# A change to a kernel

A Trainium2 kernel in raw Bass. Each change is traced through the code before it is run; then its result is given, and at the end why.

## The inputs

From the reference program:

~~~python
kernel_name = 'mk_prb_d1_jaxref_r8_15db8b'
_drawn_inputs = setup_inputs
def setup_inputs(seed: int=0):
    np.random.seed(seed)
    _w = jnp.asarray
    def _L0_attn_setup():
        import jax, jax.numpy as jnp
        import numpy as np
        B, S, D, H = (4, 256, 128, 16)
        DK = D // H
        def apply_rope(x, pos, inv_freq):
            sincos = pos[:, :, None].astype(jnp.float32) * inv_freq
            sin = jnp.repeat(jnp.sin(sincos), 2, axis=-1)[:, None]
            cos = jnp.repeat(jnp.cos(sincos), 2, axis=-1)[:, None]
            x_rot = jnp.stack([-x[..., 1::2], x[..., ::2]], axis=-1).reshape(x.shape)
            return x * cos + x_rot * sin
        key = jax.random.key(seed)
        ks = jax.random.split(key, 5)
        scale = 1.0 / np.sqrt(D)
        x = jax.random.normal(ks[0], (B, S, D), dtype=jnp.float32)
        W_q = jax.random.normal(ks[1], (D, D), dtype=jnp.float32) * scale
        W_k = jax.random.normal(ks[2], (D, D), dtype=jnp.float32) * scale
        W_v = jax.random.normal(ks[3], (D, D), dtype=jnp.float32) * scale
        W_o = jax.random.normal(ks[4], (D, D), dtype=jnp.float32) * scale
        return {'x': x, 'W_q': W_q, 'W_k': W_k, 'W_v': W_v, 'W_o': W_o}
    _L0_attn_in = _L0_attn_setup()
    def _L0_ffn_setup():
        import jax, jax.numpy as jnp
        import numpy as np
        E, K, D, F = (8, 2, 128, 512)
        EPS = 1e-06
        B, S = (2, 128)
        key = jax.random.key(seed)
        ks = jax.random.split(key, 6)
        s_in = 1.0 / np.sqrt(D)
        s_mid = 1.0 / np.sqrt(F)
        return {'x': jax.random.normal(ks[0], (B, S, D), dtype=jnp.float32), 'Wg': jax.random.normal(ks[1], (D, E), dtype=jnp.float32) * s_in, 'gamma': jnp.ones((E, D), dtype=jnp.float32), 'beta': jnp.zeros((E, D), dtype=jnp.float32), 'W1': jax.random.normal(ks[2], (E, D, F), dtype=jnp.float32) * s_in, 'b1': jnp.zeros((E, F), dtype=jnp.float32), 'W2': jax.random.normal(ks[3], (E, F, D), dtype=jnp.float32) * s_mid, 'b2': jnp.zeros((E, D), dtype=jnp.float32)}
    _L0_ffn_in = _L0_ffn_setup()
    _d = {'L0_attn_x': _L0_attn_in['x'], 'L0_attn_W_q': _L0_attn_in['W_q'], 'L0_attn_W_k': _L0_attn_in['W_k'], 'L0_attn_W_v': _L0_attn_in['W_v'], 'L0_attn_W_o': _L0_attn_in['W_o'], 'L0_ffn_Wg': _L0_ffn_in['Wg'], 'L0_ffn_gamma': _L0_ffn_in['gamma'], 'L0_ffn_beta': _L0_ffn_in['beta'], 'L0_ffn_W1': _L0_ffn_in['W1'], 'L0_ffn_b1': _L0_ffn_in['b1'], 'L0_ffn_W2': _L0_ffn_in['W2'], 'L0_ffn_b2': _L0_ffn_in['b2']}
    _x0 = _d['L0_attn_x']
    _d['L0_attn_x'] = jax.random.normal(jax.random.fold_in(jax.random.key(seed), 1), (4, 1024, 128), dtype=_x0.dtype)
    del _x0
    return _d
def setup_inputs(seed=0):
    import zlib
    import numpy as np
    out = dict(_drawn_inputs(seed))
    spreads = {'L0_ffn_gamma': (1.0, 0.2),
     'L0_ffn_beta': (0.0, 0.316),
     'L0_ffn_b1': (0.0, 0.319),
     'L0_ffn_b2': (0.0, 0.1)}
    factors = {}
    for name, (base, spread) in spreads.items():
        noise = np.random.default_rng([zlib.crc32(name.encode()), seed]).standard_normal(out[name].shape)
        drawn = base * np.exp(spread * noise) if base else spread * noise
        out[name] = jnp.asarray(drawn.astype(out[name].dtype))
    for name, factor in factors.items():
        out[name] = (out[name] * factor).astype(out[name].dtype)
    return out
~~~

## The kernel

This version passes the check below. Parts that the changes do not touch are left out, as marked.

~~~python
import math
from contextlib import ExitStack
import numpy as np
import concourse.bass as bass
from concourse import mybir
F32 = mybir.dt.float32
F32R = mybir.dt.float32r
BF16 = mybir.dt.bfloat16
F16 = mybir.dt.float16
I32 = mybir.dt.int32
U32 = mybir.dt.uint32
ALU = mybir.AluOpType
ACT = mybir.ActivationFunctionType
AX = mybir.AxisListType
P = 128
B, S, D = 4, 1024, 128
H, DK = 16, 8
E, F = 8, 512
T = B * S // P
TB = S // P
CH = 512
KB = S // P
FC = F // P
VW = DK + 1
QUADS = H // 4 * B
PER_QUAD = 2 * KB
PER_BATCH = 4 * PER_QUAD
STEPS = B * PER_BATCH
# ... lines 29 to 35 left out
SLOT_TILES = 71
TILE_BUFFERS = 4
# ... lines 38 to 42 left out
W_LEN = F + F + FC + 2 + D
W2_AT, B1_AT, GA_AT, BE_AT, B2_AT = F, 2 * F, 2 * F + FC, 2 * F + FC + 1, 2 * F + FC + 2
REST = W_LEN - F
WEIGHT_BUFFERS = 4
# ... lines 47 to 50 left out
MOMENTS_AT = {1: 2, 2: 3}
VALUE_TILES = ((0, 3), (3, 6), (6, 8))
TURN_AT = {6 + 5 * k + h: (1 + k, h) for k in range(B - 1) for h in range(2)}
# ... lines 54 to 64 stand in the diff
PROJECT_AT[STEPS - 4] = (B - 1, 0)
NORM_AT = {PER_BATCH * b - 8: b for b in range(1, B)}
FLAG_AT = {PER_BATCH * b - 4: b for b in range(1, B)}
TAKEN = [n for at in (PLAIN_AT, NORM_AT, FLAG_AT, PROJECT_AT) for n in at]
SIDE = []
FFN_FROM, FFN_TO = 42, 240
# ... lines 71 to 95 stand in the diff
def bank_uses():
    count, use = [0, 0], {}
    def take(k, *piece):
        count[k] += 1
        use[piece] = count[k]
# ... lines 101 to 116 left out
        for piece in pieces:
# ... lines 118 to 122 left out
USE = bank_uses()
def score_homes():
    home, need, spare, order = [], [], {}, [0, 1]
    last = {0: -1, 1: -1, 2: -1}
    for n in range(STEPS):
        if n == 2:
            order = [2] + order
        for u in range(2):
# ... lines 131 to 134 left out
            need.append(last[pair] + 1)
            last[pair] = 2 * n + u
        if n - 1 in BOTH:
            spare[n - 1] = order[0]
            SPARE_NEED[n - 1] = last[order[0]] + 1
    return home, need, spare
SPARE_NEED = {}
HOME, NEED, SPARE = score_homes()
def build(nc, x_d, wq_d, wk_d, wv_d, wo_d, wg_d, gamma_d, beta_d, w1_d, b1_d, w2_d, b2_d, cos_d, sin_d, const_d,
          out_d):
    ctx = ExitStack()
    with ctx:
        def sb(name, shape, dt=F32):
            return ctx.enter_context(nc.sbuf_tensor(name, shape, dt))
# ... lines 149 to 154 stand in the diff
        xnT = sb("xnT", [P, T * P])
        v9 = sb("v9", [P, B, KB, H, VW])
        ring = sb("ring", [P, UNITS, 2, CH])
# ... lines 158 to 166 left out
        y_in = [home[:, k * 2 * TB * D:(k + 1) * 2 * TB * D] for home in (xn_flat, w_flat) for k in range(2)]
# ... lines 168 to 170 left out
        tile_at, named_at = 2 * GROUP * P, 2 * GROUP * (P + SLOT_TILES)
        tile_mark = [marks[:, tile_at + k * GROUP * SLOT_TILES:tile_at + (k + 1) * GROUP * SLOT_TILES]
                     .rearrange("p (i c j) -> p i c j", j=2, c=SLOT_TILES) for k in range(2)]
        named = [marks[:, named_at + k * 2 * GROUP * SLOT_TILES:named_at + (k + 1) * 2 * GROUP * SLOT_TILES]
                 .rearrange("p (i v c j) -> p i v c j", v=2, j=2, c=SLOT_TILES) for k in range(2)]
        places_at = named_at + 4 * GROUP * SLOT_TILES
        all_places = marks[:, places_at:places_at + 2 * P].rearrange("p (c j) -> p c j", j=2)
        all_tiles = marks[:, places_at + 2 * P:places_at + 2 * (P + SLOT_TILES)].rearrange("p (c j) -> p c j", j=2)
        w_tile = [xn_flat[:, k * W_LEN:(k + 1) * W_LEN] for k in range(WEIGHT_BUFFERS - 1)] + [sb("w_last", [P, W_LEN])]
        work = sb("work", [P, 18 * P])
        xt = [work[:, k * P:(k + 1) * P] for k in range(TILE_BUFFERS)]
# ... lines 182 to 187 stand in the diff
        totals, not_first = (work[:, k * T * E:(k + 1) * T * E] for k in (7, 8))
        turned = [sb(f"turned{k}", [P, CH]) for k in range(4)]
        rotated = [sb(f"rotated{k}", [P, CH]) for k in range(3)]
        cos, sin = sb("cos", [P, S]), sb("sin", [P, S])
        const = sb("const", [P, 5 * P + 2 * T])
        ident, not_before = const[:, 0:P], const[:, P:2 * P]
        head_row = const[:, 2 * P:2 * P + 2 * H]
        iota_e, iota_t = const[:, 3 * P:3 * P + E], const[:, 3 * P + E:3 * P + E + SLOT_TILES + 2]
        row_name, iota_p = const[:, 4 * P - 1:4 * P], const[:, 4 * P:5 * P]
        pick_name = const[:, 5 * P:5 * P + 2 * T]
        wr = sb("wr", [P, 4, D])
        wT = sb("wT", [P, 4, D])
# ... lines 200 to 240 left out
        sc = [ctx.enter_context(nc.psum_tensor(f"sc{k}", [P, 2 * CH], F32)) for k in range(3)]
        acc = ctx.enter_context(nc.psum_tensor("acc", [P, CH], F32))
        aside_bank = ctx.enter_context(nc.psum_tensor("aside_bank", [P, CH], F32))
        second_acc, bank = sc[2][:, 0:CH], [aside_bank[:, :], sc[2][:, CH:2 * CH]]
        x_in = [sem(f"x_in{b}") for b in range(B)]
        const_in, wqk_in, wv_in, wo_in, gate_in, rope_in, rows_in, exp_in = (
            sem(n) for n in ("const_in", "wqk_in", "wv_in", "wo_in", "gate_in", "rope_in", "rows_in", "exp_in"))
        dve, xh_scale, ones_ok = (sem(n) for n in ("dve", "xh_scale", "ones_ok"))
        pool_step = sem("pool_step")
        w_sq_ok, w_sum_ok, gain_ok = (sem(n) for n in ("w_sq_ok", "w_sum_ok", "gain_ok"))
        rope_rot = sem("rope_rot")
        mom_ok, rstd_ok, low_dve = sem("mom_ok"), sem("rstd_ok"), sem("low_dve")
        xn_dve, xn_pool, xh_ok = (sem(n) for n in ("xn_dve", "xn_pool", "xh_ok"))
        v_one, shift_zero, xh_out, ws_ok = (sem(n) for n in ("v_one", "shift_zero", "xh_out", "ws_ok"))
        halves_ok, mark_ok, token_ok, indices_ok = (sem(n) for n in ("halves_ok", "mark_ok", "token_ok", "indices_ok"))
        not_first_ok = sem("not_first_ok")
        wqk_tr, wv_tr, wT_ok, wvg_ok, wo_sorted = (sem(n) for n in ("wqk_tr", "wv_tr", "wT_ok", "wvg_ok", "wo_sorted"))
        proj, rope_out, high_ok, low_ok = (sem(n) for n in ("proj", "rope_out", "high_ok", "low_ok"))
        v_act, v_ok = (sem(n) for n in ("v_act", "v_ok"))
        bank_full = [sem(f"bank_full{k}") for k in range(2)]
        bank_taken = [sem(f"bank_taken{k}") for k in range(2)]
        sine_ok, sum_ok, sq_ok, flag_ok, table_in, head_ok = (
            sem(n) for n in ("sine_ok", "sum_ok", "sq_ok", "flag_ok", "table_in", "head_ok"))
        first_in, later_q_in = sem("first_in"), sem("later_q_in")
        stack_in = [sem(f"stack_in{k}") for k in range(2)]
        s_mm, e_ok, pv_mm, acc_out, oT_ok = (sem(n) for n in ("s_mm", "e_ok", "pv_mm", "acc_out", "oT_ok"))
        gap_ok, gate_exp, pick_ok, slot_ok, owner_ok = (sem(n) for n in ("gap_ok", "gate_exp", "pick_ok", "slot_ok",
                                                                         "owner_ok"))
        base_ok, merged, out_ok = (sem(n) for n in ("base_ok", "merged", "out_ok"))
# ... lines 270 to 275 stand in the diff
            [sem(f"{n}{b}") for b in range(B)] for n in
            ("m_wide", "m_mm", "m_red", "m_tr", "m_chain", "m_split", "m_in"))
        block = ctx.enter_context(nc.Block())
        def wait(eng, s, value):
            if value > 0:
# ... lines 281 to 293 stand in the diff
            return range(PER_BATCH * b - 1, PER_BATCH * (b + 1) - 1)
        def load_side(eng, q, cols, landed, s, copies):
            g = q % 4
            for c in copies:
                part = c // 2 if s == 0 else c % 2
                eng.dma_start(stack[q % 2][s][c:P:COPIES, cols], hl[32 * g:32 * g + 32, s, part, cols]
                              ).then_inc(landed, 16)
        @block.sync
        def _(sp):
            sp.dma_start(x[:, 0:TB, :], x_d[0].rearrange("(p t) d -> p t d", t=TB)).then_inc(x_in[0], 16)
            sp.dma_start(wr[:, 2, :], wv_d).then_inc(wv_in, 16)
            sp.dma_start(wvg[:, D:D + E], wg_d).then_inc(gate_in, 16)
# ... lines 306 to 324 left out
            for e in range(E):
                sp.dma_start(w_rest[:, e, W2_AT - F:W2_AT].rearrange("p (c d) -> p c d", c=FC),
                             w2_d[e].rearrange("(c p) d -> p c d", p=P)).then_inc(exp_in, 16)
                sp.dma_start(w_rest[:, e, B2_AT - F:B2_AT - F + D], b2_d[e:e + 1, :].to_broadcast([P, D])).then_inc(exp_in, 16)
            def weights(t):
                e = sp.value_load(owner[0:1, t:t + 1], min_val=0, max_val=E - 1)
                if t >= WEIGHT_BUFFERS:
                    rows_are_out(sp, t - WEIGHT_BUFFERS)
                k = t % WEIGHT_BUFFERS
                sp.dma_start(w_tile[k][:, 0:F], w1_d[bass.ds(e, 1), :, :].rearrange("o p f -> (o p) f")
# ... lines 335 to 340 stand in the diff
                for k in range(TILE_BUFFERS):
                    sp.wait_ge(y_out[k], 16 * len(range(k, SLOT_TILES, TILE_BUFFERS)))
# ... lines 343 to 353 left out
            for b in range(B):
                sp.wait_ge(flag_ok, b + 1)
                fast = sp.value_load(flag[0:1, b:b + 1], min_val=0, max_val=1)
                for n in body_steps(b):
                    q, step = (n + 1) // PER_QUAD, (n + 1) % PER_QUAD
                    if step == 0:
                        with sp.If(fast == 0):
                            store_max(q)
                    if step == (2 if (q + 1) % 4 else 8) and 1 <= q < QUADS - 1:
# ... lines 363 to 369 left out
                                         xn[:, TB * later:TB * (later + 1), :]).then_inc(xh_out, 16)
                    if n == TOKENS_AT:
# ... lines 372 to 379 stand in the diff
                        load_outputs()
            for b in range(B):
                sp.wait_ge(merged, b + 1)
                for h in range(2):
                    t = TB * b + 4 * h
                    sp.wait_ge(bank_taken[0], USE["out", b, h])
# ... lines 386 to 389 left out
        def _(pool):
# ... lines 391 to 398 left out
            def rsqrt_of(src, dst, ts, eps, done):
                after(nc.gpsimd.tensor_scalar(small[:, 9, ts], src, eps, None, ALU.add))
                nc.gpsimd.tensor_tensor(small[:, dst, ts], small[:, 9, ts], small[:, 10, ts], ALU.pow).then_inc(done, 1)
# ... lines 402 to 404 left out
            def normed(t):
                nc.gpsimd.tensor_scalar(xn[:, t, :], x[:, t, :], small[:, 6, t:t + 1], small[:, 8, t:t + 1],
                                        ALU.mult, ALU.add).then_inc(xn_pool, 1)
# ... lines 408 to 441 left out
            for t in range(T):
                if t % 4 == 0:
                    b, h = t // TB, t // 4 % 2
                    pool.wait_ge(bank_taken[1 if t == 4 else 0], USE["turn", b, h])
# ... lines 446 to 452 left out
            def split(b, r):
# ... lines 454 to 456 left out
                nc.gpsimd.tensor_tensor(turned[r][:, :], turned[r][:, :], rotated[r % 3][:, :], ALU.add).then_inc(sum_ok, 1)
# ... lines 458 to 462 left out
                nc.gpsimd.tensor_tensor(hl[:, s, 1, at], turned[r][:, :], hl[:, s, 0, at], ALU.subtract
                                        ).then_inc(low_ok, 1)
# ... lines 465 to 472 stand in the diff
                if t == TILE_BUFFERS:
                    pool.wait_ge(ws_ok, 1)
                if TILE_BUFFERS <= t < TILE_BUFFERS + T // 4:
                    for base in range(4 * (t - TILE_BUFFERS), 4 * (t - TILE_BUFFERS) + 4):
                        nc.gpsimd.tensor_scalar(x[:, base, :], x[:, base, :], small[:, 13, base:base + 1],
                                                small[:, 14, base:base + 1], ALU.mult, ALU.add).then_inc(base_ok, 1)
                if t >= SCATTER_LAG:
                    done = t - SCATTER_LAG
                    rows_are_out(pool, done)
                    pool.indirect_dma_start(out=y_d[:, :], in_=ys[done % TILE_BUFFERS], in_offset=None,
                                            out_offset=bass.IndirectOffsetOnAxis(ap=token[:, 1, done:done + 1], axis=0)
                                            ).then_inc(y_out[done % TILE_BUFFERS], 16)
                for piece, split_round in SPLIT_ROUND.items():
                    if t == split_round:
                        split(*piece)
        @block.tensor
# ... lines 489 to 496 stand in the diff
            pe.wait_ge(ones_ok, 1)
            warm(WARM[0])
            pe.wait_ge(const_in, 16)
            pe.wait_ge(wqk_in, 32)
            for k in range(2):
                last = nc.tensor.transpose(acc[:, k * D:(k + 1) * D], wr[:, k, :], ident)
            last.then_inc(wqk_tr, 1)
            pe.wait_ge(wv_in, 16)
            nc.tensor.transpose(second_acc[:, 0:D], wr[:, 2, :], ident).then_inc(wv_tr, 1)
            def turn(b, h):
# ... lines 507 to 511 left out
                last.then_inc(bank_full[k], 1)
            def turn_first():
                for u in range(4):
# ... lines 515 to 517 left out
                    if u % 2:
                        last.then_inc(bank_full[k], 1)
            def xnT_is_there(b, h):
                pe.wait_ge(bank_taken[1 if (b, h) == (0, 1) else 0], USE["turn", b, h])
            def values_of(k, tiles):
# ... lines 523 to 525 left out
                last.then_inc(bank_full[k], 1)
# ... lines 527 to 538 left out
            def plain(b, r):
                c, s = ROPE_ORDER[r]
                enter_bank(0, "plain", b, r)
                project_qk(bank[0], b, c, 2 * s).then_inc(bank_full[0], 1)
            def head_norms(b):
# ... lines 544 to 549 left out
                last.then_inc(bank_full[0], 1)
            def check_bound(b):
                enter_bank(0, "bound", b)
                nc.tensor.transpose(bank[0][0:1, 0:P], norms[:, :], ident).then_inc(bank_full[0], 1)
# ... lines 554 to 556 left out
            def project_rotated():
                enter_bank(1, "rotated", 0)
                project_front(bank[1], 2, 1).then_inc(bank_full[1], 1)
            def project_plain():
                enter_bank(0, "plain", 0, 2)
                project_front(bank[0], 2, 0).then_inc(bank_full[0], 1)
# ... lines 563 to 570 left out
            pe.wait_ge(bank_taken[1], USE["second half",])
# ... lines 572 to 593 left out
            def scores(n, u, slow):
# ... lines 595 to 598 left out
                for i in range(2):
                    r = 32 * (2 * u + i)
                    dst = pair[:, i * CH:(i + 1) * CH]
# ... lines 602 to 607 left out
            def maxima(q):
                b, base = q // 4, q % 4
                qs, ks = wide
                wait(pe, e_ok, 2 * PER_QUAD * q)
                wait(pe, tile_taken, len([n for n in TWO_AT if n < PER_QUAD * q]))
# ... lines 613 to 615 left out
                for n in range(4 * TB):
                    j, t = n // TB, n % TB
                    wait(pe, m_red[b], 4 * TB * base + n - 1)
# ... lines 619 to 625 left out
                nc.tensor.transpose(sc[0][0:4 * TB, 0:P], mx[:, :], ident).then_inc(m_tr[b], 1)
                pe.wait_ge(m_in[b], 16 * 8 * (base + 1))
            def weigh(n):
                qh, kb = n // KB, n % KB
                b, g = qh // 8, qh // 2 % 4
                if kb == 0:
                    wait(pe, acc_out, qh)
# ... lines 633 to 638 left out
            def turn_wo():
                pe.wait_ge(wo_sorted, 1)
                enter_bank(0, "wo")
                nc.tensor.transpose(bank[0][:, 0:D], wo_by_head[:, :], ident).then_inc(bank_full[0], 1)
            def turn_rows():
                pe.wait_ge(rows_in, 48)
                enter_bank(0, "rows")
                nc.tensor.transpose(bank[0][:, 0:48], rows[0:48, :], ident[0:48, 0:48]).then_inc(bank_full[0], 1)
            def ranks():
                pe.wait_ge(pick_ok, 1)
                enter_bank(0, "ranks")
                nc.tensor.matmul(bank[0][:, 0:T * E], not_before, cnt[:, 0, :, :], start=True, stop=True)
                nc.tensor.matmul(bank[0][:, T * E:2 * T * E], ones[:, :], cnt[:, 0, :, :], start=True, stop=True
                                 ).then_inc(bank_full[0], 1)
            def invert(g):
                pe.wait_ge(mark_ok, g + 1)
                enter_bank(0, "invert", g)
                for i in range(GROUP):
                    last = nc.tensor.matmul(bank[0][:, 0:2 * SLOT_TILES], place_mark[g % 2][:, i // 2, :, i % 2],
# ... lines 658 to 671 stand in the diff
                    last = nc.tensor.matmul(bank[0][:, c * P:(c + 1) * P],
# ... lines 673 to 693 stand in the diff
                enter_bank(0, "out", b, h)
                for i in range(4):
                    last = nc.tensor.matmul(bank[0][:, i * D:(i + 1) * D],
                                            oT[:, h * CH + i * P:h * CH + (i + 1) * P], woT[:, :], start=True,
# ... lines 698 to 704 stand in the diff
                    turn_rows()
                if n in TURN_AT:
                    turn(*TURN_AT[n])
                if n in VALUES_AT:
                    values(*VALUES_AT[n])
                if n == RANKS_AT:
# ... lines 711 to 713 left out
                if n in PLAIN_AT:
                    plain(*PLAIN_AT[n])
                if n in PROJECT_AT:
                    project_out(*PROJECT_AT[n])
# ... lines 718 to 724 stand in the diff
                    head_norms(NORM_AT[n])
                if n in FLAG_AT:
                    check_bound(FLAG_AT[n])
            def attend(b, slow):
                following = None
                for n in body_steps(b):
# ... lines 731 to 738 left out
                    elif n + 1 == KB // 2:
                        pe.wait_ge(stack_in[0], loads_into(0, 1))
                    elif n + 1 == KB:
                        pe.wait_ge(later_q_in, 16 * COPIES)
                    elif (n + 1) % PER_QUAD == 0:
# ... lines 744 to 746 left out
                    if n + 1 == 2:
                        pe.wait_ge(bank_taken[1], USE["rotated", 0])
# ... lines 749 to 755 stand in the diff
                        scores(n + 1, u, slow)
                    if n == -1 and not slow:
# ... lines 758 to 762 left out
                    if n >= 0:
                        if n % PER_BATCH == 0 and n > 0:
                            pe.wait_ge(v_ok, len(VALUE_TILES) * (n // PER_BATCH))
# ... lines 766 to 792 left out
        def _(act):
# ... lines 794 to 799 left out
            nc.scalar.activation(small[:, 1, 0:1], ident[:, 0:1], ACT.Exp).then_inc(table_in, 1)
# ... lines 801 to 809 left out
            nc.scalar.copy(wvg[:, 0:D], second_acc[:, 0:D]).then_inc(wvg_ok, 1)
# ... lines 811 to 813 left out
            act.wait_ge(bank_full[1], USE["second half",])
            nc.scalar.copy(xnT[:, 2 * P:4 * P], bank[1][:, 0:2 * P]).then_inc(bank_taken[1], 1)
            def first_values(m):
                k = FRONT_BANK[m]
                act.wait_ge(bank_full[k], USE["values", 0, m])
                src = bank[k][:, 0:2 * (D + E)].rearrange("p (t c) -> p t c", t=2)
                nc.scalar.copy(v9[:, 0, 2 * m:2 * m + 2, :, 0:DK],
                               src[:, :, 0:D].rearrange("p t (h d) -> p t h d", h=H)).then_inc(v_act, 1)
                nc.scalar.copy(score[:, 2 * m:2 * m + 2, :], src[:, :, D:D + E]).then_inc(bank_taken[k], 1)
            def first_square(r, src, made):
                act.wait_ge(proj, made)
                nc.scalar.activation(square[0][r], src, ACT.Square).then_inc(sq_ok, 1)
            first_square(0, sc[0][:, 0:CH], 1)
            first_square(1, sc[1][:, 0:CH], 4)
            act.wait_ge(bank_full[1], USE["turn", 0, 1])
            nc.scalar.copy(xnT[:, CH:2 * CH], bank[1]).then_inc(bank_taken[1], 1)
# ... lines 830 to 838 left out
            for n in range(STEPS):
                for u in range(2):
                    act.wait_ge(s_mm, 2 * n + u + 1)
                    nc.scalar.activation(ring[:, (2 * n + u) % UNITS, :, :],
                                         sc[HOME[2 * n + u]][:, :].rearrange("p (h c) -> p h c", h=2),
                                         ACT.Exp, scale=SCALE / (1 << SCORE_BITS)).then_inc(e_ok, 1)
# ... lines 845 to 852 left out
        def _(v):
# ... lines 854 to 858 left out
            def bank_is_full(k, *piece):
                v.wait_ge(bank_full[k], USE[piece])
# ... lines 861 to 893 left out
            def bound(b):
                bank_is_full(0, "norm", b)
                nc.vector.reduce_max(norms[:, :], bank[0], AX.X).then_inc(bank_taken[0], 1)
            def decide(b):
# ... lines 898 to 901 left out
                last.then_inc(bank_taken[0], 1)
                v.wait_ge(bank_taken[0], USE["bound", b])
# ... lines 904 to 918 left out
            for t in range(4):
                nc.vector.tensor_scalar(xn[:, t, :], x[:, t, :], mv[:, t, 0:1], small[:, 6, t:t + 1],
                                        ALU.subtract, ALU.mult).then_inc(xn_dve, 1)
            bank_is_full(0, "turn", 0, 0)
            nc.vector.tensor_copy(xnT[:, 0:2 * P], bank[0][:, 0:2 * P]).then_inc(bank_taken[0], 1)
# ... lines 924 to 964 left out
            def maxima(q):
# ... lines 966 to 972 left out
                nc.vector.tensor_scalar(wide[0][:, :], qs[:, :], missing[:, :], None, ALU.mult).then_inc(m_wide[b], 1)
# ... lines 974 to 978 left out
                wait(v, m_in[b], 16 * 8 * base)
# ... lines 980 to 1000 left out
            def take_wo():
                bank_is_full(0, "wo")
                nc.vector.tensor_copy(woT[:, :], bank[0][:, 0:D]).then_inc(bank_taken[0], 1)
            def take_rows():
# ... lines 1005 to 1008 left out
                nc.vector.tensor_copy(w_rest[:, :, BE_AT - F], bank[0][:, 40:48]).then_inc(bank_taken[0], 1)
            def take_turned(b, h):
                bank_is_full(0, "turn", b, h)
                at = b * S + h * CH
                nc.vector.tensor_copy(xnT[:, at:at + CH], bank[0]).then_inc(bank_taken[0], 1)
            def take_values(b, m):
                t0, t1 = VALUE_TILES[m]
                bank_is_full(0, "values", b, m)
                src = bank[0][:, 0:(t1 - t0) * (D + E)].rearrange("p (t c) -> p t c", t=t1 - t0)
                nc.vector.tensor_copy(v9[:, b, t0:t1, :, 0:DK],
                                      src[:, :, 0:D].rearrange("p t (h d) -> p t h d", h=H)).then_inc(v_ok, 1)
                nc.vector.tensor_copy(score[:, TB * b + t0:TB * b + t1, :], src[:, :, D:D + E]
                                      ).then_inc(bank_taken[0], 1)
            def tops(b, h):
                if b == 0:
                    v.wait_ge(bank_taken[1], USE["values", 0, 3])
                else:
                    v.wait_ge(bank_taken[0], USE["values", b, len(VALUE_TILES) - 1])
# ... lines 1027 to 1041 left out
            def take_ranks():
# ... lines 1043 to 1045 left out
                nc.vector.tensor_copy(behind, bank[0][:, 0:T * E].rearrange("p (t e) -> p t e", e=E)
                                      ).then_inc(bank_taken[0], 1)
            def gates():
# ... lines 1049 to 1057 left out
                nc.vector.tensor_scalar(small[:, 13, :], small[:, 11, :], 1.0, None, ALU.add).then_inc(ws_ok, 1)
            def place():
                v.wait_ge(bank_taken[0], USE["ranks",])
# ... lines 1061 to 1111 left out
            def take_named(g):
                bank_is_full(0, "invert", g)
                group = bank[0][:, 0:2 * SLOT_TILES].rearrange("p (v c) -> p v c", v=2)
                if g == 0:
                    nc.vector.tensor_copy(names[:, :, :], group).then_inc(bank_taken[0], 1)
                else:
                    v.wait_ge(bank_taken[0], USE["invert", g - 1])
                    nc.vector.tensor_tensor(names[:, :, :], names[:, :, :], group, ALU.add
                                            ).then_inc(bank_taken[0], 1)
            def tokens():
                v.wait_ge(bank_taken[0], USE["invert", GROUPS - 1])
# ... lines 1123 to 1136 left out
                nc.vector.scalar_tensor_tensor(out=token[:, 1, :], in0=row, scalar=float(2 * TB), in1=half_f[:, 1, :],
                                               op0=ALU.mult, op1=ALU.add).then_inc(token_ok, 1)
            def take_plain(b, r):
                bank_is_full(0, "plain", b, r)
                v.wait_ge(low_ok, 4 * b - 1)
                times(turned[r][:, :], bank[0], r, cos)
                if r == 3:
                    v.wait_ge(sum_ok, 4 * (b - 1) + 1)
                nc.vector.stream_shuffle(rotated[r % 3][:, :], bank[0], SWAPPED).then_inc(bank_taken[0], 1)
            def take_sine(b, r):
                v.wait_ge(bank_taken[0], USE["plain", b, r])
                times(rotated[r % 3][:, :], rotated[r % 3][:, :], r, sin).then_inc(sine_ok, 1)
            def add_out(b, h):
                t = TB * b + 4 * h
                bank_is_full(0, "out", b, h)
                v.wait_ge(base_ok, t + 4)
                if b == B - 1:
# ... lines 1154 to 1164 stand in the diff
                    last = nc.vector.tensor_scalar(hT[t % 2][:, c, :], bank[0][:, c * P:(c + 1) * P],
# ... lines 1166 to 1182 stand in the diff
                y = y_in[b].rearrange("p (t k d) -> p t k d", t=TB, k=2)
                for k in range(2):
                    for u in range(TB):
                        t = TB * b + u
                        last = nc.vector.scalar_tensor_tensor(out=x[:, t, :], in0=y[:, u, k, :],
                                                              scalar=small[:, 2 + k, t:t + 1], in1=x[:, t, :],
                                                              op0=ALU.mult, op1=ALU.add)
                    if k == 0:
                        link(last)
                last.then_inc(merged, 1)
# ... lines 1193 to 1200 stand in the diff
                    divide(n // KB - 1)
                if n == WO_AT:
# ... lines 1203 to 1220 left out
                if n == OWNER_AT:
                    owners()
                if n == GATES_AT:
# ... lines 1224 to 1228 left out
                if n in PLAIN_AT:
                    take_plain(*PLAIN_AT[n])
                if n == TOKENS_AT:
                    tokens()
# ... lines 1233 to 1240 stand in the diff
                    bound(NORM_AT[n])
                if n in FLAG_AT:
# ... lines 1243 to 1245 left out
            def attend(b, slow):
                following = None
                for n in body_steps(b):
# ... lines 1249 to 1252 left out
                    if not slow and n == PER_BATCH * b + BRANCH_AT and b + 1 < B:
# ... lines 1254 to 1294 left out
def kernel(**inputs):
# ... lines 1296 to 1302 left out
    for name, a in given:
        arrays[name] = a
        args.append(nc.dram_tensor(name, a.shape, mybir.dt.from_np(a.dtype), kind="ExternalInput").ap())
    args.append(nc.dram_tensor("out", (B, S, D), F32, kind="ExternalOutput").ap())
    build(nc, *args)
    return run_bass_kernel_spmd(nc, [arrays], core_ids=[0]).results[0]["out"]
~~~

## The check

Each version is built for the chip and then run in the instruction-level simulator with its race detector on. The run must end, and the outputs must be finite and agree with the reference within bounds. A version can fail by a data race, a semaphore race, a deadlock, NaN or inf, wrong values, a read of memory that it has not written, or a refusal by the build. The simulator fills memory that was never written with NaN and refuses most reads of bytes that still belong to an earlier tile.

## Change 1, to the kernel above

~~~diff
--- before.py
+++ after.py
@@ -54,11 +54,11 @@
 VALUES_AT = {8 + 5 * k + m: (1 + k, m) for k in range(B - 1) for m in range(len(VALUE_TILES))}
 TOP_AT = {4: (0, 0), 5: (0, 1), 11: (1, 0), 12: (1, 1), 17: (2, 0), 18: (2, 1), 20: (3, 0), 21: (3, 1)}
 XH_AT = 18
-ROUTE_AT, RANKS_AT, SLOTS_AT, OWNER_AT, GATES_AT = 21, 24, 24, 37, 43
+ROUTE_AT, RANKS_AT, SLOTS_AT, OWNER_AT, GATES_AT = 21, 23, 24, 37, 43
 INVERT_AT = {n: g for g, n in enumerate(range(29, 29 + GROUPS))}
 MARK_AT = {n: g for g, n in enumerate((26, 27, 29, 30, 31, 32, 33, 34))}
 TOKENS_AT = 36
-PLAIN_AT = {n: (1, r) for r, n in enumerate((38, 40, 46, 50))}
+PLAIN_AT = {n: (1, r) for r, n in enumerate((38, 44, 48, 50))}
 PLAIN_AT.update({PER_BATCH * b + n: (b + 1, r) for b in range(1, B - 1) for r, n in enumerate((34, 38, 42, 46))})
 BRANCH_AT = 62
 PROJECT_AT = {PER_BATCH * (b + 1) + 2 * (h + 1): (b, h) for b in range(B - 1) for h in range(2)}
@@ -71,25 +71,24 @@
 PAIRS = range(FFN_FROM, FFN_TO, 2)
 FREE = [n for n in PAIRS if n not in TAKEN]
 MORE = len(FREE) - (SLOT_TILES + 1)
-SECOND_PAIRS = []
-for m in range(MORE):
-    SECOND_PAIRS.append(next(n for n, k in zip(FREE[1:], FREE) if n >= PER_BATCH + (STEPS - PER_BATCH) // MORE * m
-                             and n not in SECOND_PAIRS and k not in SECOND_PAIRS and n not in SIDE and k not in SIDE))
+SECOND_PAIRS = [PER_BATCH * b + n for n in (14, 26) for b in range(1, B)][:MORE]
 ONE_AT, TWO_AT = {}, {}
 for n, following in zip(FREE, FREE[1:] + [STEPS]):
     if n not in SECOND_PAIRS and len(ONE_AT) < SLOT_TILES:
         ONE_AT[n] = len(ONE_AT)
     if following not in SECOND_PAIRS:
         TWO_AT[n] = len(TWO_AT)
+del TWO_AT[FREE[0]]
 TWO_STEP = {k: n for n, k in TWO_AT.items()}
 BOTH = [n for n in TWO_AT if n in ONE_AT]
-assert len(ONE_AT) == SLOT_TILES and len(TWO_AT) == SLOT_TILES + 1 and all(n in BOTH for n in SIDE)
+assert len(ONE_AT) == SLOT_TILES and len(TWO_AT) == SLOT_TILES and all(n in BOTH for n in SIDE)
 SINE_AT = {n + 1: piece for n, piece in PLAIN_AT.items()}
-SQUARE_AT = {n + 5: piece for n, piece in PLAIN_AT.items() if piece[0] > 1}
-SQUARE_AT.update({n: (1, r) for r, n in enumerate((43, 45, 50, 54))})
-SPLIT_ROUND = {piece: 3 if n < FFN_FROM else 5 + max(k for k, step in TWO_STEP.items() if step < n)
+SQUARE_AT = {next(m for m in (n + 7, n + 5, n + 9) if m - 1 in BOTH): piece for n, piece in PLAIN_AT.items() if piece[0] > 1}
+SQUARE_AT.update({n: (1, r) for r, n in enumerate((43, 47, 53, 55))})
+SPLIT_ROUND = {piece: 3 if n < FFN_FROM else 5 + max([k for k, step in TWO_STEP.items() if step < n], default=0)
                for n, piece in SINE_AT.items()}
-WEIGHTS_AT = {n: k + 3 for n, k in TWO_AT.items() if k >= 1 and k + 3 < SLOT_TILES}
+WEIGHTS_AT = {n: k + 3 for n, k in TWO_AT.items() if k + 3 < SLOT_TILES}
+ROWS_AT = {n: k + 3 for n, k in ONE_AT.items() if k + 3 < SLOT_TILES}
 LOAD_AT = FFN_TO
 MERGE_AT = {LOAD_AT + n: b for b, n in enumerate((4, 6, 9, 10))}
 FRONT_BANK = (0, 1, 1, 1)
@@ -149,6 +148,7 @@
         def sem(name):
             return ctx.enter_context(nc.semaphore(name))
         xh_d = nc.dram_tensor("normed", [T * P, D], F32, kind="Internal").ap()
+        rows_d = nc.dram_tensor("tile_rows", [TILE_BUFFERS, 4 * P, P // 4], F32, kind="Internal").ap()
         y_d = nc.dram_tensor("token_out", [FIRST_ROW + 2 * T * P, D], F32, kind="Internal").ap()
         x = sb("x", [P, T, D])
         xn = sb("xn", [P, T, D])
@@ -182,6 +182,7 @@
         ys = [work[:, (TILE_BUFFERS + k) * P:(TILE_BUFFERS + k + 1) * P] for k in range(TILE_BUFFERS)]
         xsT = [work[:, k * P:(k + 1) * P] for k in (8, 9)]
         hT = [work[:, (10 + FC * k) * P:(10 + FC * (k + 1)) * P].rearrange("p (c n) -> p c n", c=FC) for k in range(2)]
+        xq, xr = [sb(f"xq{k}", [P, P]) for k in range(2)], sb("xr", [P, P])
         cnt = work[:, 0:4 * T * E].rearrange("p (a t e) -> p a t e", a=4, e=E)
         pick = work[:, 4 * T * E:6 * T * E].rearrange("p (a t e) -> p a t e", a=2, e=E)
         behind = work[:, 6 * T * E:7 * T * E].rearrange("p (t e) -> p t e", e=E)
@@ -270,6 +271,9 @@
         w_in = [sem(f"w_in{k}") for k in range(WEIGHT_BUFFERS)]
         tile_full, tile_taken = sem("tile_full"), sem("tile_taken")
         y_home = [sem(f"y_home{b}") for b in range(B)]
+        columns_ok, blocks_ok = sem("columns_ok"), sem("blocks_ok")
+        rows_home = [sem(f"rows_home{k}") for k in range(2)]
+        rows_out = [sem(f"rows_out{k}") for k in range(TILE_BUFFERS)]
         xt_in = [sem(f"xt_in{k}") for k in range(TILE_BUFFERS)]
         y_out = [sem(f"y_out{k}") for k in range(TILE_BUFFERS)]
         m_wide, m_mm, m_red, m_tr, m_chain, m_split, m_in = (
@@ -281,13 +285,12 @@
                 eng.wait_ge(s, value)
         def tile_home(n):
             return sc[SPARE[n]] if n in BOTH else aside_bank
-        def is_turned(eng, t):
-            if t == 0:
-                eng.wait_ge(bank_taken[0], USE["first tile",])
-            else:
-                eng.wait_ge(tile_taken, t)
+        def rows_are_spread(eng, t):
+            eng.wait_ge(rows_out[t % TILE_BUFFERS], 16 * ((t - 1) // TILE_BUFFERS + 1 if t % TILE_BUFFERS else t // TILE_BUFFERS))
+        def rows_are_home(eng, t):
+            eng.wait_ge(rows_home[t % 2], 16 * ((t + 1) // 2))
         def rows_are_out(eng, t):
-            eng.wait_ge(tile_taken, t + 2)
+            eng.wait_ge(tile_taken, t + 1)
         def loads_into(k, quads):
             return 16 * COPIES * (2 * quads - (k == 0))
         def body_steps(b):
@@ -335,6 +338,18 @@
                              ).then_inc(w_in[k], 16)
                 sp.dma_start(w_tile[k][:, F:W_LEN], w_rest[:, bass.ds(e, 1), :].rearrange("p o w -> p (o w)")
                              ).then_inc(w_in[k], 16)
+            def spread_rows(t):
+                k = t % TILE_BUFFERS
+                sp.wait_ge(xt_in[k], 16 * (t // TILE_BUFFERS + 1))
+                if t - TILE_BUFFERS >= 1:
+                    rows_are_home(sp, t - TILE_BUFFERS)
+                sp.dma_start(rows_d[k].rearrange("(j p) d -> p j d", j=4),
+                             xt[k].rearrange("p (j d) -> p j d", j=4)).then_inc(rows_out[k], 16)
+            def load_rows(t):
+                k = t % TILE_BUFFERS
+                rows_are_spread(sp, t)
+                wait(sp, columns_ok, t - 2)
+                sp.dma_start(xq[t % 2][:, :], rows_d[k].rearrange("(p i) d -> p (i d)", i=4)).then_inc(rows_home[t % 2], 16)
             def load_outputs():
                 for k in range(WEIGHT_BUFFERS):
                     sp.wait_ge(w_in[k], 32 * len(range(k, SLOT_TILES, WEIGHT_BUFFERS)))
@@ -372,8 +387,18 @@
                         sp.wait_ge(exp_in, 16 * 2 * E)
                         sp.wait_ge(owner_ok, 1)
                         sp.wait_ge(bank_taken[0], USE["invert", GROUPS - 1])
-                        for t in range(WEIGHT_BUFFERS):
-                            weights(t)
+                        weights(0)
+                        weights(1)
+                        spread_rows(1)
+                        spread_rows(2)
+                        load_rows(1)
+                        weights(2)
+                        weights(3)
+                    if n in ROWS_AT:
+                        spread_rows(ROWS_AT[n])
+                        load_rows(ROWS_AT[n] - 1)
+                    if ONE_AT.get(n) == SLOT_TILES - 3:
+                        load_rows(SLOT_TILES - 1)
                     if n in WEIGHTS_AT:
                         weights(WEIGHTS_AT[n])
                     if n == LOAD_AT:
@@ -465,8 +490,10 @@
             pool.wait_ge(token_ok, 1)
             for t in range(SLOT_TILES + SCATTER_LAG):
                 if t < SLOT_TILES:
-                    if t >= TILE_BUFFERS:
-                        is_turned(pool, t - TILE_BUFFERS)
+                    if t == TILE_BUFFERS:
+                        pool.wait_ge(bank_full[0], USE["first tile",])
+                    elif t > TILE_BUFFERS:
+                        rows_are_spread(pool, t - TILE_BUFFERS)
                     pool.indirect_dma_start(out=xt[t % TILE_BUFFERS], out_offset=None, in_=xh_d[:, :],
                                             in_offset=bass.IndirectOffsetOnAxis(ap=token[:, 0, t:t + 1], axis=0)
                                             ).then_inc(xt_in[t % TILE_BUFFERS], 16)
@@ -489,8 +516,6 @@
         def _(pe):
             def enter_bank(k, *piece):
                 wait(pe, bank_taken[k], USE[piece] - 1)
-            def tiles_are_taken(n):
-                wait(pe, tile_taken, len([m for m in TWO_AT if m < n]))
             def warm(count):
                 for k in range(count):
                     nc.tensor.matmul(sc[k % 2][:, 0:P], ones[:, :], ones[:, :], start=True, stop=True)
@@ -658,14 +683,15 @@
                                             named[g % 2][:, i // 2, :, :, i % 2].rearrange("p v c -> p (v c)"),
                                             start=(i == 0), stop=(i == GROUP - 1))
                 last.then_inc(bank_full[0], 1)
-            def turn_tile(dst, t):
-                pe.wait_ge(xt_in[t % TILE_BUFFERS], 16 * (t // TILE_BUFFERS + 1))
-                return nc.tensor.transpose(dst[:, 0:P], xt[t % TILE_BUFFERS], ident)
             def first_tile():
                 enter_bank(0, "first tile")
-                turn_tile(bank[0], 0).then_inc(bank_full[0], 1)
+                pe.wait_ge(xt_in[0], 16)
+                nc.tensor.transpose(bank[0][:, 0:P], xt[0], ident).then_inc(bank_full[0], 1)
             def layer_one(k):
-                is_turned(pe, k)
+                if k == 0:
+                    pe.wait_ge(bank_taken[0], USE["first tile",])
+                else:
+                    pe.wait_ge(columns_ok, k)
                 pe.wait_ge(w_in[k % WEIGHT_BUFFERS], 32 * (k // WEIGHT_BUFFERS + 1))
                 enter_bank(0, "one", k)
                 for c in range(FC):
@@ -673,21 +699,17 @@
                                             w_tile[k % WEIGHT_BUFFERS][:, c * P:(c + 1) * P], xsT[k % 2], start=True,
                                             stop=True)
                 last.then_inc(bank_full[0], 1)
-            def layer_two_and_turn(k, n):
-                home = tile_home(n)
+            def layer_two(k, n):
+                home, t = tile_home(n), k - 1
+                pe.wait_ge(bank_taken[0], USE["one", t])
                 if n in BOTH:
                     pe.wait_ge(e_ok, SPARE_NEED[n])
                 else:
                     pe.wait_ge(bank_taken[0], USE["second", k])
-                if k + 1 < SLOT_TILES:
-                    last = turn_tile(home, k + 1)
-                if k > 0:
-                    t = k - 1
-                    pe.wait_ge(bank_taken[0], USE["one", t])
-                    for c in range(FC):
-                        last = nc.tensor.matmul(home[:, P:2 * P], hT[t % 2][:, c, :],
-                                                w_tile[t % WEIGHT_BUFFERS][:, W2_AT + c * D:W2_AT + (c + 1) * D],
-                                                start=(c == 0), stop=(c == FC - 1))
+                for c in range(FC):
+                    last = nc.tensor.matmul(home[:, 0:D], hT[t % 2][:, c, :],
+                                            w_tile[t % WEIGHT_BUFFERS][:, W2_AT + c * D:W2_AT + (c + 1) * D],
+                                            start=(c == 0), stop=(c == FC - 1))
                 last.then_inc(tile_full, 1)
             def project_out(b, h):
                 pe.wait_ge(oT_ok, 2 * b + h + 1)
@@ -698,7 +720,8 @@
                                             stop=True)
                 last.then_inc(bank_full[0], 1)
             def aside(n):
-                tiles_are_taken(n)
+                if n - 2 in TWO_AT and n - 2 not in BOTH:
+                    pe.wait_ge(tile_taken, TWO_AT[n - 2])
                 if n == WO_AT:
                     turn_wo()
                 if n == COLUMNS_AT:
@@ -718,7 +741,7 @@
                 if n == FFN_FROM - 1:
                     first_tile()
                 if n in TWO_AT:
-                    layer_two_and_turn(TWO_AT[n], n)
+                    layer_two(TWO_AT[n], n)
                 if n in ONE_AT:
                     layer_one(ONE_AT[n])
                 if n in NORM_AT:
@@ -749,7 +772,7 @@
                     if n + 1 >= 2:
                         pe.wait_ge(e_ok, NEED[2 * n + 3])
                         if n - 1 in BOTH:
-                            pe.wait_ge(tile_taken, TWO_AT[n - 1] + 1)
+                            pe.wait_ge(tile_taken, TWO_AT[n - 1])
                     for u in range(2):
                         if n + 1 == 1:
                             pe.wait_ge(e_ok, u + 1)
@@ -1154,11 +1177,22 @@
                     v.wait_ge(merged, B)
                 nc.vector.tensor_tensor(x[:, t:t + 4, :], bank[0].rearrange("p (t d) -> p t d", t=4),
                                         x[:, t:t + 4, :], ALU.add).then_inc(bank_taken[0], 1)
-            def columns(src, t):
+            def columns(t):
                 k = t % WEIGHT_BUFFERS
                 v.wait_ge(w_in[k], 32 * (t // WEIGHT_BUFFERS + 1))
-                return nc.vector.tensor_scalar(xsT[t % 2], src[:, 0:P], w_tile[k][:, GA_AT:GA_AT + 1],
-                                               w_tile[k][:, BE_AT:BE_AT + 1], ALU.mult, ALU.add)
+                scale, offset = w_tile[k][:, GA_AT:GA_AT + 1], w_tile[k][:, BE_AT:BE_AT + 1]
+                if t == 0:
+                    bank_is_full(0, "first tile")
+                    nc.vector.tensor_scalar(xsT[0], bank[0][:, 0:P], scale, offset, ALU.mult, ALU.add
+                                            ).then_inc(bank_taken[0], 1)
+                    return
+                rows_are_home(v, t)
+                wait(v, columns_ok, t - 1)
+                nc.vector.transpose(xr[:, :], xq[t % 2][:, :]).then_inc(blocks_ok, 1)
+                v.wait_ge(blocks_ok, t)
+                nc.vector.tensor_scalar(xsT[t % 2].rearrange("p (t i) -> p i t", i=4),
+                                        xr[:, :].rearrange("p (i t) -> p i t", i=4), scale, offset, ALU.mult, ALU.add
+                                        ).then_inc(columns_ok, 1)
             def relu(t):
                 bank_is_full(0, "one", t)
                 for c in range(FC):
@@ -1166,17 +1200,12 @@
                                                    w_tile[t % WEIGHT_BUFFERS][:, B1_AT + c:B1_AT + c + 1], 0.0, ALU.add,
                                                    ALU.max)
                 last.then_inc(bank_taken[0], 1)
-            def rows_and_columns(k, n):
-                home = tile_home(n)
-                v.wait_ge(tile_full, k + 1)
-                if k > 0:
-                    t = k - 1
-                    wait(v, y_out[t % TILE_BUFFERS], 16 * (t // TILE_BUFFERS))
-                    last = nc.vector.tensor_tensor(ys[t % TILE_BUFFERS], home[:, P:2 * P],
-                                                   w_tile[t % WEIGHT_BUFFERS][:, B2_AT:B2_AT + D], ALU.add)
-                if k + 1 < SLOT_TILES:
-                    last = columns(home, k + 1)
-                last.then_inc(tile_taken, 1)
+            def tile_out(k, n):
+                home, t = tile_home(n), k - 1
+                v.wait_ge(tile_full, k)
+                wait(v, y_out[t % TILE_BUFFERS], 16 * (t // TILE_BUFFERS))
+                nc.vector.tensor_tensor(ys[t % TILE_BUFFERS], home[:, 0:D],
+                                        w_tile[t % WEIGHT_BUFFERS][:, B2_AT:B2_AT + D], ALU.add).then_inc(tile_taken, 1)
             def merge(b):
                 v.wait_ge(y_home[b], 16)
                 v.wait_ge(base_ok, TB * (b + 1))
@@ -1193,8 +1222,10 @@
             def aside(n):
                 if n % KB == 0 and n > 0:
                     take_sums(n // KB - 1)
+                if ONE_AT.get(n, SLOT_TILES) + 1 < SLOT_TILES:
+                    columns(ONE_AT[n] + 1)
                 if n in TWO_AT:
-                    rows_and_columns(TWO_AT[n], n)
+                    tile_out(TWO_AT[n], n)
                 if n in ONE_AT:
                     relu(ONE_AT[n])
                 if n % KB == 0 and n > 0:
@@ -1233,8 +1264,7 @@
                 if n in PROJECT_AT:
                     add_out(*PROJECT_AT[n])
                 if n == FFN_FROM - 1:
-                    bank_is_full(0, "first tile")
-                    columns(bank[0], 0).then_inc(bank_taken[0], 1)
+                    columns(0)
                 if n in SINE_AT:
                     take_sine(*SINE_AT[n])
                 if n in NORM_AT:
~~~

### Trace

1. The hunks, in order.
   - Schedule: RANKS_AT goes 24 to 23 and PLAIN_AT for batch 1 becomes 38, 44, 48, 50. SECOND_PAIRS is a fixed list, TWO_AT loses FREE[0], SQUARE_AT and SPLIT_ROUND move, and ROWS_AT is new.
   - Buffers: DRAM rows_d [4, 512, 32], SBUF xq[2] and xr (1.5 KiB per partition together), and 8 semaphores.
   - Helpers: rows_are_spread, rows_are_home, and rows_are_out with t+1.
   - SP: spread_rows and load_rows. Pool: the gather waits on the spread.
   - PE: the tile transpose leaves all tiles but 0, layer_two writes columns 0:D, and tiles_are_taken is narrowed.
   - DVE: columns(t) by block transpose, and tile_out.

2. Do the schedule counts hold? PER_QUAD = 16, PER_BATCH = 64, STEPS = 256. PAIRS has 99 entries. Taken inside it: 44, 48, 50; 98, 102, 106, 110, 162, 166, 170, 174; 56, 120, 184; 60, 124, 188; 66, 68, 130, 132, 194, 196. That is 23, so FREE has 76 and MORE = 4. SECOND_PAIRS = [78, 142, 206, 90], all free and none adjacent. ONE_AT has 71. TWO_AT gets 76 - 4 = 72 entries and then loses FREE[0] = 42, giving values 1..71. The assert holds. The first free steps are 42 (ONE 0), 46 (ONE 1, TWO 1), 52 (2, 2), 54 (3, 3). Step 76 has ONE only, 78 has TWO only, and the last, 238, has TWO 71 only.

3. Does the permutation give the transpose? The spread writes row 128j+p of rows_d with xt[p, 32j:32j+32]. The load takes rows 4q+i, so xq[q, 32i+d] = xt[4(q%32)+i, 32(q//32)+d]. The Trainium skill's VectorE page gives a 4×4 grid of independently transposed 32×32 blocks, so xr[32J+r, 32I+c] = xt[4c+I, 32J+r]. The write puts xr column 32i+t at xsT column 4t+i, which is xt[4t+i, partition]. The result is the full transpose. Shapes are [P,4,32] on both sides; all operands are fp32 SBUF.

4. Spread and load counters. rows_out: t=1 waits 16, t=4 waits 16 (first use of slot 0), t=5 waits 32, t=70 (slot 2) waits 16·18, and slot 2 spreads 2, 6, ..., 70 are 18. rows_home: t=1 16 on [1], t=2 16 on [0], t=3 32, t=70 16·35 on [0], with 35 even loads. These agree. All tiles are covered: TOKENS_AT does spreads 1, 2 and load 1; ROWS_AT for k=0..67 does spread k+3 and load k+2, reaching spread 70 and load 69; ONE 68 loads 70.

5. Can rows_d or xq be overwritten early? Spread t waits for load t-4 home. Load t waits columns_ok t-2, which follows the block transpose that read xq[t%2]. Load t also cannot be issued before load t-2 landed, so two loads never fill one rows_home count together. The skill's warning about two DMAs sharing a semaphore is thereby met. The DRAM write-then-read pair is closed by load_rows's `rows_are_spread(sp, t)`.

6. xt reuse: gather 4 waits bank_full "first tile", the PE read of xt[0]; gather 5 waits spread 1; gather 8 waits spread 4 (16 on rows_out[0]). Spread t itself waits xt_in at 16·(t//4+1). Closed on both sides.

7. DVE side. columns(k+1) runs at ONE k. xsT[(k+1)%2] was last read by layer_one(k-1), and relu(k-1) waited for that matmul. xr reuse waits columns_ok t-1, and reading xr waits blocks_ok t. hT[k%2] was read by layer_two(k-1), finished before tile_out(k-1) at an earlier step. layer_one(k) waits columns_ok k, and layer_two(k) waits bank_taken "one", k-1. tile_out(k) brings tile_taken to k, so tile t is out at t+1, which matches rows_are_out, scores' `TWO_AT[n - 1]` and maxima's length count.

8. Does removing tiles_are_taken expose a PSUM bank? For BOTH steps the home is an sc tensor, and the step after waits tile_taken before scores. For 78, 90, 142, 206 and 238 the home is aside_bank, which is bank[0]. The next step carries no printed bank use (79, 91, 143, 207, 239 are in no printed PE table), and the step two later waits TWO_AT[n-2] first. The value USE["second", k] comes from lines left out of bank_uses.

9. Weights: weights(k+3) at TWO k waits tile_taken ≥ k, meaning tile k-1, the last user of that buffer, is out. At step 46 weights(4) waits 1. DVE reaches tile_out(1) after columns(2), whose load went out at step 42. columns(4) at step 54 uses weights(4), issued at 46.

10. Deadlock between SP, Pool and DVE? Spread k+3 at ONE k needs gather k+3, which sits behind scatter k+2-SCATTER_LAG, needing tile_taken ≥ k+3-SCATTER_LAG. DVE reaches k at this step (from a step with ONE only, such as 76, at the next free step) without load k+2, so for this wait a lag of 3 or more is enough. SCATTER_LAG is left out. The old schedule hints at it: piece (1,2) split in round 6, behind tile_taken ≥ 8-lag, and its square was at step 50 when three tiles were taken, fitting a lag of at least 5 if the square waits there. New (1,1) splits in round 5, needing 6-lag, with one taken by 47; (1,2) in round 6 needs 7-lag, with two by 53. Both fit lag 5.

11. Splits blocking gathers: (1,0) in round 3 (sine 39), (1,1) in round 5 (sine 45), (1,2) and (1,3) in round 6 (sines 49 and 51). Spread 6 at step 54 needs gather 6, behind split (1,1) only; spread 7 at 58 needs gather 7, behind sine 51. Each sine comes earlier than the step that needs the gather. SQUARE_AT for n=98 takes 105 since 104 is in BOTH; 102, 106 and 110 give 109, 113 and 117, all distinct. ws_ok for gather 4 comes from GATES_AT = 43, before spread 4 at 46.

12. RANKS_AT = 23 follows ROUTE_AT = 21 and precedes place at 24, which waits USE["ranks"]. TURN_AT ends at 17 and VALUES_AT at 20, so no printed bank piece crosses it. The lines that increment pick_ok are left out.

13. Space: growth is 1.5 KiB per partition and 8 semaphores; the SBUF total cannot be formed from the printed lines.

14. Weighing: no printed access is left unordered, the counts agree at first, middle and last trips, and the permutation is exact. The riskiest new access is the load of rows_d after its spread, closed by `rows_are_spread(sp, t)`; next is the reuse of bank 0 after a second-pair step, closed by the n-2 wait. Remaining doubt lies in SCATTER_LAG and the unprinted users of SQUARE_AT. The forecast is a pass.

Verdict before the run: it passes the check (chance of passing: 77 in 100).

### Result

The version passed the check. It also gave the right result on a Trainium2 chip.

## Why change 1 passed

A near version failed with a data race:

~~~text
RaceCondition: Single-core race (core 0)
WRITE(xr) without proper synchronization with prior op READ(xr) which is DVE instruction #329, but this WRITE is only synchronized with DVE instructions through #328.
[cut]
~~~

From that version to this one:

~~~diff
--- before.py
+++ after.py
@@ -1188,4 +1188,5 @@
                     return
                 rows_are_home(v, t)
+                wait(v, columns_ok, t - 1)
                 nc.vector.transpose(xr[:, :], xq[t % 2][:, :]).then_inc(blocks_ok, 1)
                 v.wait_ge(blocks_ok, t)
~~~

`xr` is one scratch tile for every routed tile after tile 0. In `columns(t)`, `nc.vector.transpose` writes it and `nc.vector.tensor_scalar` reads it, raising `columns_ok`. Before the next transpose, `wait(v, columns_ok, t - 1)` requires the reads of tiles 1 to t-1. At t=1 the helper skips the zero wait; at t=2 it requires one read, at t=70 sixty-nine.

The near version lacks only that line. Its message says a WRITE of `xr` is unordered with READ #329 and synchronized only through #328. The `tensor_scalar` in `columns` is the only printed instruction that reads `xr`, so #329 is that instruction; #328 is likely the transpose before it. `v.wait_ge(blocks_ok, t)` covers the write, not that read. The next `rows_are_home(v, t)` brings no later guarantee, since `load_rows(t)` waits only for `columns_ok` at t-2.

The rule applied comes from the message: a same-engine write after a read needs an ordering path here. The Trainium skill's VectorE page measures missing semaphores for read-after-write, and describes a pipeline drain between operations, while noting that a next operation that is not held starts earlier. It shows no damage for write-after-read, so chip harm from the near version is unclear and not run. The version with the wait passed both the simulator and the chip.

The trace in hindsight. The forecast was right. Step 7 closed the deciding risk with "xr reuse waits columns_ok t-1".

Step 11 has two false statements. "behind split (1,1) only": gather 6 also follows split (1,0), placed in round 3. "ws_ok for gather 4": gather 4 is issued before `pool.wait_ge(ws_ok, 1)` in that round; the wait holds gather 5, spread at step 52.

Step 10 guessed `SCATTER_LAG`, and steps 8 and 12 leaned on left-out `USE` values and the increment of `pick_ok`. The simulator pass settles that these unseen parts cause no deadlock or reported race there, but not the value of the lag.

To carry over. When a change puts a single scratch tile between two VectorE instructions, check both directions: the wait from write to read, and the wait from the last read to the next write, because the first does not supply the second to the race checker.
